# A change to a kernel

A Trainium2 kernel in raw Bass. Each change is traced through the code before it is run; then its result is given, and at the end why.

## The inputs

From the reference program:

~~~python
kernel_name = 'mk_xattn_seq_d1_seqx_r4_74084b'
_drawn_inputs = setup_inputs
def setup_inputs(seed: int=0):
    np.random.seed(seed)
    _w = jnp.asarray
    def _rec_inputs():
        import jax
        import jax.numpy as jnp
        _rk = jax.random.key(seed)
        x = -0.0002928 + 1 * jax.random.normal(jax.random.fold_in(_rk, 1), (2, 512, 256), jnp.float32)
        _lenS = 512 - jax.random.randint(jax.random.fold_in(_rk, 7), (2,), 0, max(1, 512 // 4) + 1, jnp.int32)
        _lenS2 = 1024 - jax.random.randint(jax.random.fold_in(_rk, 8), (2,), 0, max(1, 1024 // 4) + 1, jnp.int32)
        _ctx_1024P = jax.random.normal(jax.random.fold_in(_rk, 11), (2, 16, 256), jnp.float32)
        _ctx_1024c = jax.random.dirichlet(jax.random.fold_in(_rk, 511), 0.3 * jnp.ones((16,), jnp.float32), (2, 1024))
        _ctx_1024t = jnp.einsum('bsk,bkd->bsd', _ctx_1024c, _ctx_1024P)
        _ctx_1024t = _ctx_1024t * jax.lax.rsqrt(jnp.mean(jnp.square(_ctx_1024t)) + 1e-12) * 0.953939
        ctx_1024 = -1.39393e-06 + 0.999914 * (_ctx_1024t + 0.3 * jax.random.normal(jax.random.fold_in(_rk, 611), (2, 1024, 256), jnp.float32))
        return (x, ctx_1024)
    x, ctx_1024 = _rec_inputs()
    def _L0_xattn_setup():
        import jax, jax.numpy as jnp
        import numpy as np
        B, Q, KV = (2, 512, 512)
        D_MODEL = 256
        N_HEADS = 16
        D_KV = 64
        EPS = 1e-06
        key = jax.random.key(seed)
        ks = jax.random.split(key, 7)
        s = 0.02
        return {'hidden_states': jax.random.normal(ks[0], (B, Q, D_MODEL), jnp.float32), 'key_value_states': jax.random.normal(ks[1], (B, KV, D_MODEL), jnp.float32), 'wq': jax.random.normal(ks[2], (D_MODEL, N_HEADS * D_KV), jnp.float32) * s, 'wk': jax.random.normal(ks[3], (D_MODEL, N_HEADS * D_KV), jnp.float32) * s, 'wv': jax.random.normal(ks[4], (D_MODEL, N_HEADS * D_KV), jnp.float32) * s, 'wo': jax.random.normal(ks[5], (N_HEADS * D_KV, D_MODEL), jnp.float32) * s, 'norm_w': jnp.ones((D_MODEL,), jnp.float32)}
    _L0_xattn_all = _L0_xattn_setup()
    _L0_xattn_in = {k: v for k, v in _L0_xattn_all.items() if k in ('wq', 'wk', 'wv', 'wo', 'norm_w')}
    del _L0_xattn_all
    return {'x': x, 'ctx_1024': ctx_1024, 'L0_xattn_wq': _L0_xattn_in['wq'], 'L0_xattn_wk': _L0_xattn_in['wk'], 'L0_xattn_wv': _L0_xattn_in['wv'], 'L0_xattn_wo': _L0_xattn_in['wo'], 'L0_xattn_norm_w': _L0_xattn_in['norm_w']}
def setup_inputs(seed=0):
    import zlib
    import numpy as np
    out = dict(_drawn_inputs(seed))
    spreads = {'L0_xattn_norm_w': (1.0, 0.6)}
    factors = {}
    for name, (base, spread) in spreads.items():
        noise = np.random.default_rng([zlib.crc32(name.encode()), seed]).standard_normal(out[name].shape)
        drawn = base * np.exp(spread * noise) if base else spread * noise
        out[name] = jnp.asarray(drawn.astype(out[name].dtype))
    for name, factor in factors.items():
        out[name] = (out[name] * factor).astype(out[name].dtype)
    return out
~~~

## The kernel

This version passes the check below.

~~~python
import concourse.bass as bass
from concourse import mybir
from contextlib import ExitStack
def cross_attention_program(nc, x, ctx_in, wq, wk, wv, wo, norm_w, out):
    fp32 = mybir.dt.float32
    f32r = mybir.dt.float32r
    ALU = mybir.AluOpType
    ACT = mybir.ActivationFunctionType
    AX = mybir.AxisListType
    P = 128
    B, Q, D = x.shape
    KV = ctx_in.shape[1]
    INNER = wq.shape[1]
    DK = 64
    EPS = 1e-6
    NT = INNER // P
    NG = B * NT
    DC = D // P
    KT = KV // P
    QT = Q // P
    BANK = 512
    KH_ = KV // BANK
    NX = B * Q // P
    NC = B * KV // P
    NP = 4
    ROWS = 2 * QT
    NMAX = 2 * QT * KH_
    ctx = ExitStack()
    with ctx:
        def sb(name, shape, dt):
            return ctx.enter_context(nc.sbuf_tensor(name, shape, dt))
        def sem(name):
            return ctx.enter_context(nc.semaphore(name))
        cT = sb("cT", [P, 2, DC, B * KV], f32r)
        xT = sb("xT", [P, 2, DC, B * Q], f32r)
        wT = sb("w_split", [P, 2, 2, DC, P], f32r)
        kst = sb("k_stacks", [P, 2, 2, 2, KV], f32r)
        qst = sb("q_stacks", [P, 2, 2, 2, Q], f32r)
        khl = sb("k_split", [P, 2, KV], f32r)
        qhl = sb("q_split", [P, 2, Q], f32r)
        ctxT = sb("ctxT", [P, B, NT, Q], fp32)
        probs = sb("probs", [P, NP, 2, Q], fp32)
        vals = sb("vals", [P, 2, KT, P], fp32)
        wraw = sb("w_raw", [P, 2, DC, P], fp32)
        acc = sb("acc", [P, 2, Q], fp32)
        accp = sb("acc_pool", [P, 2, Q], fp32)
        rec = sb("rec", [P, Q], fp32)
        xres = sb("xres", [P, NX, D], fp32)
        wo_raw = sb("wo_raw", [P, NT, D], fp32)
        osb = sb("osb", [P, 4, D], fp32)
        mask = sb("mask", [ROWS, ROWS, P], fp32)
        ident = sb("ident", [P, P], fp32)
        ones = sb("ones", [P, DK], fp32)
        nw = sb("nw", [P, DC], fp32)
        ssq = sb("ssq", [P, NX], fp32)
        rstd = sb("rstd", [P, NX], fp32)
        half = sb("minus_half", [P, NX], fp32)
        mpart = sb("mpart", [P, 2 * QT, KH_], fp32)
        mcol = sb("mcol", [P, 2 * QT], fp32)
        v_dram = nc.dram_tensor("v_scratch", [B * KV, INNER], fp32, kind="Internal").ap()
        craw = ctxT[:, 0, :, :].rearrange("p a (b d) -> p (a b) d", d=D)
        xn = ctxT[:, 1, 0:NX * D // Q, :].rearrange("p a (b d) -> p (a b) d", d=D)
        wv_raw = probs[:, 0:2].rearrange("p s j q -> p s (j q)")
        stage = probs[:, 2:4].rearrange("p s j q -> p (s j) q")
        wv_hl = [kst[:, 1, i].rearrange("p j k -> p (j k)").rearrange("p (c n) -> p c n", c=DC)
                 for i in range(2)]
        wo_hl = xT[:].rearrange("p h c t -> p h (c t)").rearrange("p h (n d) -> p h n d", d=D)
        o0 = cT[:].rearrange("p h c t -> p h (c t)").rearrange("p h (n q) -> p h n q", q=Q)
        o1_hi = kst[:, 0].rearrange("p s j k -> p (s j k)").rearrange("p (n q) -> p n q", q=Q)
        o1_lo = [qst[:, 0].rearrange("p s j q -> p (s j) q"),
                 khl[:].rearrange("p h k -> p (h k)").rearrange("p (n q) -> p n q", q=Q)]
        def o_split(b, n):
            if b == 0:
                return o0[:, 0, n, :], o0[:, 1, n, :]
            return o1_hi[:, n, :], o1_lo[n // 4][:, n % 4, :]
        ps = ctx.enter_context(nc.psum_tensor("ps", [P, 8, BANK], fp32))
        S = [ps[:, 0:2, :], ps[:, 2:4, :]]
        PV = ps[:, 4, :]
        AUX = [ps[:, 5, :], ps[:, 6, :], ps[:, 7, :]]
        ld_x = sem("ld_x")
        ld_c = [sem(f"ld_c{i}") for i in range(4)]
        ld_nw = sem("ld_nw")
        ld_wv = sem("ld_wv")
        ld_wo = sem("ld_wo")
        ld_w = sem("ld_w")
        ld_v = [sem(f"ld_v{i}") for i in range(2)]
        st_v = [sem(f"st_v{i}") for i in range(4)]
        st_o = [sem(f"st_o{i}") for i in range(4)]
        const = sem("const")
        sq_done = sem("sq_done")
        ms_done = sem("ms_done")
        rstd_done = sem("rstd_done")
        xn_done = sem("xn_done")
        tr_ready = sem("tr_ready")
        tr_hi = sem("tr_hi")
        tr_lo = sem("tr_lo")
        wv_hi = sem("wv_hi")
        wv_lo = sem("wv_lo")
        w_hi = sem("w_hi")
        w_lo = sem("w_lo")
        v_ready = sem("v_ready")
        v_act = sem("v_act")
        v_dve = sem("v_dve")
        aux_ready = sem("aux_ready")
        aux_free = sem("aux_free")
        hi_done = sem("hi_done")
        st_j = [sem(f"st_j{j}") for j in range(2)]
        st_2 = sem("st_2")
        mcol_ready = sem("mcol_ready")
        s_ready = sem("s_ready")
        p_ready = sem("p_ready")
        pv_done = sem("pv_done")
        ctx_evac = sem("ctx_evac")
        norm_done = sem("norm_done")
        add_dve = sem("add_dve")
        add_pool = sem("add_pool")
        wo_hi = sem("wo_hi")
        wo_lo = sem("wo_lo")
        o_hi = sem("o_hi")
        o_lo = sem("o_lo")
        o_res = sem("o_res")
        zeroed = sem("zeroed")
        rows_k = sem("rows_k")
        rows_q = sem("rows_q")
        PLAN = [[],
                [("max", i) for i in range(0, 4)],
                [("max", i) for i in range(4, 7)] + [("den", 0)],
                [("k", 0), ("k", 1)],
                [("max", i) for i in range(7, 11)],
                [("max", i) for i in range(11, 16)],
                [("q", 0), ("maxT", 0)],
                []]
        PROJECTIONS = [("k", 0), ("k", 1), ("q", 0)]
        UNITS = [u for units in PLAN for u in units]
        PER = len(UNITS)
        def has(g, what):
            if not isinstance(g, int):
                return True
            return {"den": g >= 1, "k": g < NG - 2, "q": g < NG - 2, "max": g < NG - 1, "maxT": g < NG - 1}[what]
        def order(g):
            if g == -2:
                return PROJECTIONS
            if g == -1:
                return [("max", i) for i in range(NMAX)] + [("maxT", 0)] + PROJECTIONS
            return [u for u in UNITS if has(g, u[0])]
        def before(g):
            return sum(len(order(h)) for h in range(-2, g))
        def aux(g, what, i=0):
            if isinstance(g, int):
                n = before(g) + order(g).index((what, i))
                return AUX[n % 3], n
            n = before(2) - 2 * PER + UNITS.index((what, i))
            return AUX[n % 3], PER * g + n
        TAIL = before(NG - 1)
        def tail(i):
            return AUX[(TAIL + i) % 3], TAIL + i
        DEN_PREV, WO0, DEN_LAST, WO1 = 0, 1, 1 + QT, 2 + QT
        DENS_FREE = TAIL + 2
        def iterations(eng, body):
            body(0, 0, 0)
            body(1, 1, 0)
            with eng.Fori(1, NT - 2) as t:
                body(2 * t, 0, t)
                body(2 * t + 1, 1, t)
            body(NG - 4, 0, NT - 2)
            body(NG - 3, 1, NT - 2)
            body(NG - 2, 0, NT - 1)
            body(NG - 1, 1, NT - 1)
        def more_weights(t):
            return not isinstance(t, int) or t + 2 < NT
        def is_last(g):
            return isinstance(g, int) and g == NG - 1
        def is_first(g):
            return isinstance(g, int) and g == 0
        POOLED = 5
        POOL_ADDS = POOLED - 1
        DVE_ADDS = KT - POOLED
        STACKED = 4 * 16
        STACKED2 = 2 * 16
        block = ctx.enter_context(nc.Block())
        def w_columns(w, t):
            return w.rearrange("(c p) (n m) -> p c n m", p=P, m=P)[:, :, t, :]
        @block.sync
        def _(sp):
            def load_w(t):
                sp.dma_start(wraw[:, 0], w_columns(wq, t)).then_inc(ld_w, 16)
                sp.dma_start(wraw[:, 1], w_columns(wk, t)).then_inc(ld_w, 16)
            x_rows = x.rearrange("b (n p) d -> p (b n) d", p=P)
            c_rows = ctx_in.rearrange("b (n p) d -> p (b n) d", p=P)
            sp.dma_start(xres[:], x_rows).then_inc(ld_x, 16)
            for i in range(4):
                sp.dma_start(craw[:, 4 * i:4 * i + 4], c_rows[:, 4 * i:4 * i + 4]).then_inc(ld_c[i], 16)
            with nc.allow_non_contiguous_dma(reason="256 scales, one per partition and chunk"):
                sp.dma_start(nw[:], norm_w.rearrange("(c p) -> p c", p=P)).then_inc(ld_nw, 16)
            load_w(0)
            sp.dma_start(wv_raw, wv.rearrange("(c p) n -> p c n", p=P)).then_inc(ld_wv, 16)
            sp.dma_start(wo_raw[:], wo.rearrange("(n p) d -> p n d", p=P)).then_inc(ld_wo, 16)
            def stacks(g, r):
                def copy(dst, src, done):
                    sp.dma_start(dst.bitcast(fp32), src.bitcast(fp32)).then_inc(done, 16)
                sp.wait_ge(aux_free, aux(g, "k", 1)[1] + 1)
                for j in range(2):
                    rows = slice(DK * j, DK * j + DK)
                    copy(kst[0:DK, r, 0, j], khl[rows, 0], st_j[j])
                    copy(kst[DK:P, r, 0, j], khl[rows, 1], st_j[j])
                    if j == 0:
                        sp.wait_ge(aux_free, aux(g, "q")[1] + 1)
                    copy(qst[0:DK, r, :, j], qhl[rows], st_j[j])
                    copy(qst[DK:P, r, 0, j], qhl[rows, 0], st_j[j])
                for j in range(2):
                    copy(kst[0:DK, r, 1, j], khl[DK * j:DK * j + DK, 0], st_2)
            def load_v(g, r, t):
                src = v_dram.rearrange("(b k p) (n m) -> p b k n m", p=P, k=KT, m=P)[:, r, :, t, :]
                sp.dma_start(vals[:, r], src).then_inc(ld_v[r], 16)
            stacks(-2, 0)
            sp.wait_ge(w_lo, 1)
            load_w(1)
            v_rows = v_dram.rearrange("(n p) (h c) -> p n h c", p=P, c=BANK)
            for v in range(2 * NC):
                sp.wait_ge(v_act if v % 2 == 0 else v_dve, v // 2 + 1)
                sp.dma_start(v_rows[:, v % NC, v // NC], stage[:, v % 4]).then_inc(st_v[v % 4], 16)
            for i in range(4):
                sp.wait_ge(st_v[i], 16 * (2 * NC // 4))
            load_v(0, 0, 0)
            def body(g, r, t):
                if is_last(g):
                    return
                if is_first(g):
                    sp.wait_ge(v_ready, 2 * NC)
                else:
                    sp.wait_ge(s_ready, KT * g)
                stacks(g - 1, 1 - r)
                if not is_first(g):
                    sp.wait_ge(pv_done, KT * g)
                load_v(g + 1, 1 - r, t + r)
                if r == 0 and more_weights(t):
                    sp.wait_ge(w_lo, t + 2)
                    load_w(t + 2)
            iterations(sp, body)
            o_rows = out.rearrange("b (n p) d -> p (b n) d", p=P)
            for n in range(NX):
                sp.wait_ge(o_res, n + 1)
                sp.dma_start(o_rows[:, n], osb[:, n % 4]).then_inc(st_o[n % 4], 16)
            for i in range(4):
                sp.wait_ge(st_o[i], 16 * (NX // 4))
        @block.gpsimd
        def _(pool):
            nc.gpsimd.memset(ident[:], 0.0).then_inc(zeroed, 1)
            nc.gpsimd.memset(mask[:], 0.0).then_inc(zeroed, 1)
            pool.wait_ge(zeroed, 2)
            nc.gpsimd.affine_select(out=ident[:], in_=ident[:], compare_op=ALU.not_equal, fill=1.0, base=0,
                                    pattern=[[-1, P]], channel_multiplier=1).then_inc(const, 1)
            nc.gpsimd.affine_select(out=mask[:], in_=mask[:], compare_op=ALU.not_equal, fill=1.0, base=0,
                                    pattern=[[-1, ROWS], [0, P]], channel_multiplier=1).then_inc(const, 1)
            nc.gpsimd.memset(ones[:], 1.0).then_inc(const, 1)
            nc.gpsimd.memset(half[:], -0.5).then_inc(const, 1)
            pool.wait_ge(sq_done, NX)
            nc.gpsimd.tensor_scalar(rstd[:], ssq[:], 1.0 / D, EPS, ALU.mult, ALU.add).then_inc(ms_done, 1)
            pool.wait_ge(ms_done, 1)
            pool.wait_ge(const, 4)
            nc.gpsimd.tensor_tensor(rstd[:], rstd[:], half[:], ALU.pow).then_inc(rstd_done, 1)
            def body(g, r, t):
                pool.wait_ge(p_ready, KT * g + 2)
                if not is_first(g):
                    pool.wait_ge(add_dve, DVE_ADDS * g)
                nc.gpsimd.tensor_tensor(accp[:], probs[:, 0], probs[:, 1], ALU.add).then_inc(add_pool, 1)
                for s in range(2, POOLED):
                    pool.wait_ge(p_ready, KT * g + s + 1)
                    pool.wait_ge(add_pool, POOL_ADDS * g + s - 1)
                    nc.gpsimd.tensor_tensor(accp[:], accp[:], probs[:, s % NP], ALU.add).then_inc(add_pool, 1)
            iterations(pool, body)
        @block.scalar
        def _(act):
            act.wait_ge(ld_x, 16)
            for n in range(NX):
                nc.scalar.activation(xn[:, n], xres[:, n], ACT.Square,
                                     accum_out=ssq[:, n:n + 1]).then_inc(sq_done, 1)
            act.wait_ge(ld_wv, 16)
            nc.scalar.copy(wv_hl[0], wv_raw).then_inc(wv_hi, 1)
            def split_w_hi(t):
                act.wait_ge(ld_w, 32 * (t + 1))
                nc.scalar.copy(wT[:, 0], wraw[:]).then_inc(w_hi, 1)
            split_w_hi(0)
            for u in range(2 * NC // 4):
                grp, c = u // DC, u % DC
                act.wait_ge(tr_ready, u + 1)
                nc.scalar.copy(cT[:, 0, c, BANK * grp:BANK * grp + BANK], ps[:, u % 4, :]).then_inc(tr_hi, 1)
            act.wait_ge(ld_nw, 16)
            for u in range(2 * NX // 4):
                grp, c = u // DC, u % DC
                n = u + 2 * NC // 4
                act.wait_ge(tr_ready, n + 1)
                nc.scalar.activation(xT[:, 0, c, BANK * grp:BANK * grp + BANK], ps[:, n % 4, :], ACT.Copy,
                                     scale=nw[:, c:c + 1]).then_inc(tr_hi, 1)
            def hi(g, what, i=0):
                bank, u = aux(g, what, i)
                act.wait_ge(aux_ready, u + 1)
                if not (isinstance(g, int) and g == -2):
                    for j in range(2):
                        act.wait_ge(st_j[j], STACKED * (g + 2))
                    if what == "k":
                        act.wait_ge(st_2, STACKED2 * (g + 2))
                dst = khl[:, 0, BANK * i:BANK * i + BANK] if what == "k" else qhl[:, 0, :]
                nc.scalar.copy(dst, bank).then_inc(hi_done, 1)
            for what, i in PROJECTIONS:
                hi(-2, what, i)
            for v in range(0, 2 * NC, 2):
                act.wait_ge(v_ready, v + 1)
                if v >= 4:
                    act.wait_ge(st_v[v % 4], 16 * (v // 4))
                nc.scalar.copy(stage[:, v % 4], ps[:, v % 4, :]).then_inc(v_act, 1)
            for what, i in PROJECTIONS:
                hi(-1, what, i)
            split_w_hi(1)
            for i in range(4):
                act.wait_ge(st_v[i], 16 * (2 * NC // 4))
            def exp(g, s):
                act.wait_ge(s_ready, KT * g + s + 1)
                first = is_first(g)
                if s >= 4 or not first:
                    act.wait_ge(pv_done, KT * g + s - 3)
                prev = s - NP if s >= NP else s - NP + KT
                if s >= NP or not first:
                    h = g if s >= NP else g - 1
                    if prev < POOLED:
                        act.wait_ge(add_pool, POOL_ADDS * h + max(1, prev))
                    else:
                        act.wait_ge(add_dve, DVE_ADDS * h + max(1, prev - POOLED))
                nc.scalar.activation(probs[:, s % NP], S[s % 2], ACT.Exp).then_inc(p_ready, 1)
            def evacuate(g, r, t):
                act.wait_ge(pv_done, KT * g)
                nc.scalar.copy(ctxT[:, 1 - r, t + r - 1, :], PV).then_inc(ctx_evac, 1)
            def body(g, r, t):
                last = is_last(g)
                for s in range(KT):
                    exp(g, s)
                    if s == 0:
                        if not is_first(g):
                            evacuate(g, r, t)
                        if last:
                            act.wait_ge(ld_wo, 16)
                            nc.scalar.copy(wo_hl[:, 0], wo_raw[:]).then_inc(wo_hi, 1)
                    for what, i in PLAN[s]:
                        if what in ("k", "q") and has(g, what):
                            hi(g, what, i)
                    if s == 7 and r == 1 and more_weights(t):
                        split_w_hi(t + 2)
                    if s >= 3 and last:
                        for n in range((s - 3) * NT // 5, (s - 2) * NT // 5):
                            o_hi_split(0, n)
            def o_hi_split(b, n):
                act.wait_ge(norm_done, 2 * n + b + 1)
                nc.scalar.copy(o_split(b, n)[0], ctxT[:, b, n, :]).then_inc(o_hi, 1)
            iterations(act, body)
            for n in range(NT - 1):
                o_hi_split(1, n)
            evacuate(NG, 0, NT)
            o_hi_split(1, NT - 1)
        @block.vector
        def _(dve):
            def const_rows(r):
                nc.vector.memset(kst[DK:P, r, 1].bitcast(fp32), 0.0).then_inc(rows_k, 1)
                dve.wait_ge(rows_k, 1 + 2 * r)
                nc.vector.memset(kst[DK:DK + ROWS, r, 1].bitcast(fp32), -1.0).then_inc(rows_k, 1)
            const_rows(0)
            nc.vector.memset(qst[DK:P, :, 1].bitcast(fp32), 0.0).then_inc(rows_q, 1)
            dve.wait_ge(rstd_done, 1)
            for n in range(NX):
                nc.vector.tensor_scalar(xn[:, n], xres[:, n], rstd[:, n:n + 1], None, ALU.mult).then_inc(xn_done, 1)
            dve.wait_ge(wv_hi, 1)
            nc.vector.tensor_tensor(wv_hl[1], wv_raw, wv_hl[0].bitcast(fp32), ALU.subtract).then_inc(wv_lo, 1)
            def split_w_lo(t):
                dve.wait_ge(w_hi, t + 1)
                nc.vector.tensor_tensor(wT[:, 1], wraw[:], wT[:, 0].bitcast(fp32), ALU.subtract).then_inc(w_lo, 1)
            split_w_lo(0)
            for u in range(2 * NC // 4):
                grp, c = u // DC, u % DC
                cols = slice(BANK * grp, BANK * grp + BANK)
                dve.wait_ge(tr_hi, u + 1)
                nc.vector.tensor_tensor(cT[:, 1, c, cols], ps[:, u % 4, :], cT[:, 0, c, cols].bitcast(fp32),
                                        ALU.subtract).then_inc(tr_lo, 1)
            for u in range(2 * NX // 4):
                grp, c = u // DC, u % DC
                n = u + 2 * NC // 4
                cols = slice(BANK * grp, BANK * grp + BANK)
                dve.wait_ge(tr_hi, n + 1)
                nc.vector.scalar_tensor_tensor(out=xT[:, 1, c, cols], in0=ps[:, n % 4, :], scalar=nw[:, c:c + 1],
                                               in1=xT[:, 0, c, cols].bitcast(fp32), op0=ALU.mult,
                                               op1=ALU.subtract).then_inc(tr_lo, 1)
            def lo(g, what, i=0):
                bank, _ = aux(g, what, i)
                t = khl if what == "k" else qhl
                cols = slice(BANK * i, BANK * i + BANK)
                dve.wait_ge(hi_done, 3 * (g + 2) + PROJECTIONS.index((what, i)) + 1)
                nc.vector.tensor_tensor(t[:, 1, cols], bank, t[:, 0, cols].bitcast(fp32),
                                        ALU.subtract).then_inc(aux_free, 1)
            def reduce(g, i):
                bank, u = aux(g, "max", i)
                dve.wait_ge(aux_ready, u + 1)
                nc.vector.reduce_max(mpart[:, i // KH_, i % KH_:i % KH_ + 1], bank, AX.X).then_inc(aux_free, 1)
            def combine(g):
                dve.wait_ge(aux_free, aux(g, "max", NMAX - 1)[1] + 1)
                nc.vector.reduce_max(mcol[:], mpart[:], AX.X).then_inc(mcol_ready, 1)
            def spread(g, r):
                bank, u = aux(g, "maxT")
                dve.wait_ge(aux_ready, u + 1)
                dst = qst[DK:DK + ROWS, r, 1].rearrange("p j (n q) -> p (j n) q", q=P)
                src = bank[0:ROWS, 0:P].unsqueeze(1).to_broadcast([ROWS, ROWS, P])
                nc.vector.tensor_tensor(dst, src, mask[:], ALU.mult).then_inc(aux_free, 1)
            for what, i in PROJECTIONS:
                lo(-2, what, i)
            i = 0
            for v in range(2 * NC):
                if v >= NC and i < NMAX:
                    reduce(-1, i)
                    i += 1
                if v % 2 == 1:
                    dve.wait_ge(v_ready, v + 1)
                    if v >= 4:
                        dve.wait_ge(st_v[v % 4], 16 * (v // 4))
                    nc.vector.tensor_copy(stage[:, v % 4], ps[:, v % 4, :]).then_inc(v_dve, 1)
            combine(-1)
            dve.wait_ge(const, 4)
            dve.wait_ge(rows_q, 1)
            spread(-1, 0)
            for what, i in PROJECTIONS:
                lo(-1, what, i)
            split_w_lo(1)
            const_rows(1)
            def add(g, k):
                if k > 0:
                    dve.wait_ge(add_dve, DVE_ADDS * g + k)
                if k < DVE_ADDS - 1:
                    s = POOLED + 1 + k
                    dve.wait_ge(p_ready, KT * g + s + 1)
                    ins = acc[:] if k > 0 else probs[:, POOLED % NP], probs[:, s % NP]
                else:
                    dve.wait_ge(add_pool, POOL_ADDS * (g + 1))
                    ins = acc[:], accp[:]
                nc.vector.tensor_tensor(acc[:], ins[0], ins[1], ALU.add).then_inc(add_dve, 1)
            def normalise(g, unit, b, n):
                bank, u = unit
                dve.wait_ge(aux_ready, u + 1)
                nc.vector.reciprocal(rec[:], bank).then_inc(aux_free, 1)
                dve.wait_ge(ctx_evac, g)
                dve.wait_ge(aux_free, DENS_FREE if isinstance(g, int) and g == NG else u + 1)
                nc.vector.tensor_tensor(ctxT[:, b, n, :], ctxT[:, b, n, :], rec[:], ALU.mult).then_inc(norm_done, 1)
            def o_lo_split(b, n):
                dve.wait_ge(o_hi, b * NT + n + 1)
                h, l = o_split(b, n)
                nc.vector.tensor_tensor(l, ctxT[:, b, n, :], h.bitcast(fp32), ALU.subtract).then_inc(o_lo, 1)
            def residual(n, unit):
                bank, u = unit
                dve.wait_ge(aux_ready, u + 1)
                if n >= 4:
                    dve.wait_ge(st_o[n % 4], 16 * (n // 4))
                nc.vector.tensor_tensor(osb[:, n % 4], bank[:, 0:D], xres[:, n], ALU.add).then_inc(o_res, 1)
            def body(g, r, t):
                last = is_last(g)
                if not is_first(g):
                    add(g - 1, 1)
                    add(g - 1, 2)
                for s in range(KT):
                    for what, i in PLAN[s]:
                        if not has(g, what):
                            continue
                        if what == "max":
                            reduce(g, i)
                        elif what == "den":
                            normalise(g, tail(DEN_PREV) if last else aux(g, "den"), 1 - r, t + r - 1)
                        elif what == "maxT":
                            spread(g, 1 - r)
                        else:
                            lo(g, what, i)
                    if s == 3 and last:
                        dve.wait_ge(wo_hi, 1)
                        nc.vector.tensor_tensor(wo_hl[:, 1], wo_raw[:], wo_hl[:, 0].bitcast(fp32),
                                                ALU.subtract).then_inc(wo_lo, 1)
                    if s == 5:
                        if last:
                            for n in range(NT // 2):
                                o_lo_split(0, n)
                        else:
                            combine(g)
                if last:
                    for n in range(NT // 2, NT):
                        o_lo_split(0, n)
                add(g, 0)
                if r == 1 and more_weights(t):
                    split_w_lo(t + 2)
            iterations(dve, body)
            add(NG - 1, 1)
            add(NG - 1, 2)
            for n in range(QT):
                residual(n, tail(WO0 + n))
            for n in range(NT - 1):
                o_lo_split(1, n)
            normalise(NG, tail(DEN_LAST), 1, NT - 1)
            o_lo_split(1, NT - 1)
            for n in range(QT):
                residual(QT + n, tail(WO1 + n))
        @block.tensor
        def _(pe):
            mm = nc.tensor.matmul
            pe.wait_ge(const, 1)
            for u in range(2 * (NC + NX) // 4):
                if u < 2 * NC // 4:
                    src, grp, c = craw, u // DC, u % DC
                    pe.wait_ge(ld_c[grp], 16)
                else:
                    src, grp, c = xn, (u - 2 * NC // 4) // DC, u % DC
                    pe.wait_ge(xn_done, NX)
                if u >= 4:
                    pe.wait_ge(tr_lo, u - 3)
                for i in range(4):
                    last = nc.tensor.transpose(ps[:, u % 4, P * i:P * i + P],
                                               src[:, 4 * grp + i, P * c:P * c + P], ident[:])
                last.then_inc(tr_ready, 1)
            pe.wait_ge(tr_lo, 2 * (NC + NX) // 4)
            def aux_wait(u):
                if not (isinstance(u, int) and u < 3):
                    pe.wait_ge(aux_free, u - 2)
            def split_product(bank, lhs, rhs, chunks):
                terms = [(h, l, c) for c in range(chunks) for h, l in ((0, 0), (0, 1), (1, 0))]
                for i, (h, l, c) in enumerate(terms):
                    last = mm(bank, lhs(h, c), rhs(l, c), start=(i == 0), stop=(i == len(terms) - 1))
                return last
            def project(g, what, i, b):
                bank, u = aux(g, what, i)
                aux_wait(u)
                m = 1 if what == "k" else 0
                src, col = (cT, KV * b + BANK * i) if what == "k" else (xT, Q * b)
                split_product(bank, lambda h, c: wT[:, h, m, c], lambda h, c: src[:, h, c, col:col + BANK],
                              DC).then_inc(aux_ready, 1)
            def approx_scores(g, r, i):
                bank, u = aux(g, "max", i)
                j, q, k = i // (QT * KH_), i // KH_ % QT, i % KH_
                aux_wait(u)
                mm(bank, qst[:, r, 0, j, P * q:P * q + P], kst[:, r, 0, j, BANK * k:BANK * k + BANK],
                   start=True, stop=True).then_inc(aux_ready, 1)
            def max_rows(g):
                bank, u = aux(g, "maxT")
                pe.wait_ge(mcol_ready, g + 2)
                aux_wait(u)
                nc.tensor.transpose(bank[0:ROWS, 0:P], mcol[:], ident[:]).then_inc(aux_ready, 1)
            def scores(g, r, s):
                buf = S[s % 2]
                if not (is_first(g) and s < 2):
                    pe.wait_ge(p_ready, KT * g + s - 1)
                keys = slice(P * s, P * s + P)
                for j in range(2):
                    mm(buf[:, j], kst[:, r, 0, j, keys], qst[:, r, 0, j], start=True, stop=False)
                if s == 0:
                    pe.wait_ge(aux_free, aux(g - 1, "maxT")[1] + 1)
                    pe.wait_ge(st_2, STACKED2 * (g + 1))
                    if is_first(g):
                        pe.wait_ge(rows_k, 2)
                    if isinstance(g, int) and g == 1:
                        pe.wait_ge(rows_k, 4)
                for j in range(2):
                    last = mm(buf[:, j], kst[:, r, 1, j, keys], qst[:, r, 1, j], start=False, stop=True)
                last.then_inc(s_ready, 1)
            def values(g, r, s, t):
                pe.wait_ge(p_ready, KT * g + s + 1)
                if s == 0:
                    pe.wait_ge(ld_v[r], 16 * (t + 1))
                    if not is_first(g):
                        pe.wait_ge(ctx_evac, g)
                for j in range(2):
                    rows = slice(DK * j, DK * j + DK)
                    last = mm(PV[rows, :], vals[:, r, s, rows], probs[:, s % NP, j],
                              start=(s == 0), stop=(s == KT - 1))
                last.then_inc(pv_done, 1)
            def denominators(g, unit):
                bank, u = unit
                pe.wait_ge(add_dve, DVE_ADDS * g)
                if isinstance(g, int) and g == NG:
                    tail_wait(DEN_LAST)
                else:
                    aux_wait(u)
                for j in range(2):
                    last = mm(bank[DK * j:DK * j + DK, :], ones[:], acc[:, j], start=True, stop=True)
                last.then_inc(aux_ready, 1)
            def tail_wait(i):
                if i - 3 <= DEN_PREV:
                    pe.wait_ge(aux_free, TAIL + i - 2)
                elif i - 3 == DEN_LAST:
                    pe.wait_ge(aux_free, DENS_FREE)
                else:
                    pe.wait_ge(o_res, i - 3 - WO0 + 1 - (i - 3 > DEN_LAST))
            def output(b, n, i):
                bank, _ = tail(i)
                tail_wait(i)
                rows = slice(P * n, P * n + P)
                split_product(bank[:, 0:D], lambda h, c: o_split(b, c)[h][:, rows], lambda l, c: wo_hl[:, l, c],
                              NT).then_inc(aux_ready, 1)
            pe.wait_ge(w_lo, 1)
            for what, i in PROJECTIONS:
                project(-2, what, i, 0)
            pe.wait_ge(wv_lo, 1)
            i = 0
            for v in range(2 * NC):
                if v >= 4:
                    pe.wait_ge(v_act if v % 2 == 0 else v_dve, (v - 4) // 2 + 1)
                rows = slice(P * (v % NC), P * (v % NC) + P)
                cols = slice(BANK * (v // NC), BANK * (v // NC) + BANK)
                split_product(ps[:, v % 4, :], lambda h, c: cT[:, h, c, rows], lambda l, c: wv_hl[l][:, c, cols],
                              DC).then_inc(v_ready, 1)
                if v >= NC and i < NMAX:
                    if i % (NMAX // 2) == 0:
                        pe.wait_ge(st_j[2 * i // NMAX], STACKED)
                    approx_scores(-1, 0, i)
                    i += 1
            max_rows(-1)
            for what, i in PROJECTIONS:
                project(-1, what, i, 1)
            pe.wait_ge(v_act, NC)
            pe.wait_ge(v_dve, NC)
            def body(g, r, t):
                last = is_last(g)
                for s in range(KT):
                    scores(g, r, s)
                    if s > 0:
                        values(g, r, s - 1, t)
                    elif not is_first(g):
                        values(g - 1, 1 - r, KT - 1, t + r - 1)
                    for what, i in PLAN[s]:
                        if not has(g, what):
                            continue
                        if what == "max":
                            if i % (NMAX // 2) == 0:
                                pe.wait_ge(st_j[2 * i // NMAX], STACKED * (g + 2))
                            approx_scores(g, 1 - r, i)
                        elif what == "maxT":
                            max_rows(g)
                        elif what == "den":
                            denominators(g, tail(DEN_PREV) if last else aux(g, "den"))
                        else:
                            pe.wait_ge(w_lo, t + 2)
                            project(g, what, i, r)
            iterations(pe, body)
            values(NG - 1, 1, KT - 1, NT - 1)
            pe.wait_ge(wo_lo, 1)
            pe.wait_ge(o_lo, NT)
            for n in range(QT):
                output(0, n, WO0 + n)
            denominators(NG, tail(DEN_LAST))
            pe.wait_ge(o_lo, 2 * NT)
            for n in range(QT):
                output(1, n, WO1 + n)
_INS = ['x', 'ctx_1024', 'L0_xattn_wq', 'L0_xattn_wk', 'L0_xattn_wv', 'L0_xattn_wo', 'L0_xattn_norm_w']
def kernel(**inputs):
    import numpy as _np
    import concourse.bacc as _bacc
    from concourse import mybir as _mybir
    from concourse.bass_utils import run_bass_kernel_spmd as _run
    nc = _bacc.Bacc("TRN2", target_bir_lowering=False, num_devices=1)
    arrays, args = {}, []
    for name in _INS:
        a = _np.ascontiguousarray(inputs[name])
        arrays[f"in_{name}"] = a
        args.append(nc.dram_tensor(f"in_{name}", a.shape, _mybir.dt.from_np(a.dtype), kind="ExternalInput").ap())
    args.append(nc.dram_tensor("out_0", tuple(inputs['x'].shape), _mybir.dt.float32, kind="ExternalOutput").ap())
    cross_attention_program(nc, *args)
    r = _run(nc, [arrays], core_ids=[0])
    return r.results[0]["out_0"]
~~~

## The check

Each version is built for the chip and then run in the instruction-level simulator with its race detector on. The run must end, and the outputs must be finite and agree with the reference within bounds. A version can fail by a data race, a semaphore race, a deadlock, NaN or inf, wrong values, a read of memory that it has not written, or a refusal by the build. The simulator fills memory that was never written with NaN and refuses most reads of bytes that still belong to an earlier tile.

## Change 1, to the kernel above

~~~diff
--- before.py
+++ after.py
@@ -120,16 +120,19 @@
         o_lo = sem("o_lo")
         o_res = sem("o_res")
         zeroed = sem("zeroed")
-        rows_k = sem("rows_k")
+        rows_k0 = sem("rows_k0")
+        rows_k1 = sem("rows_k1")
         rows_q = sem("rows_q")
-        PLAN = [[],
-                [("max", i) for i in range(0, 4)],
-                [("max", i) for i in range(4, 7)] + [("den", 0)],
-                [("k", 0), ("k", 1)],
-                [("max", i) for i in range(7, 11)],
-                [("max", i) for i in range(11, 16)],
-                [("q", 0), ("maxT", 0)],
-                []]
+        PLAN = [
+            [], [],
+            [("max", 0), ("max", 1)], [("max", 2), ("max", 3)],
+            [("max", 4), ("max", 5)], [("max", 6), ("den", 0)],
+            [("k", 0)], [("k", 1)],
+            [("max", 7), ("max", 8)], [("max", 9), ("max", 10)],
+            [("max", 11), ("max", 12)], [("max", 13), ("max", 14)],
+            [("max", 15)], [("q", 0)],
+            [("maxT", 0)], [],
+        ]
         PROJECTIONS = [("k", 0), ("k", 1), ("q", 0)]
         UNITS = [u for units in PLAN for u in units]
         PER = len(UNITS)
@@ -154,7 +157,8 @@
         TAIL = before(NG - 1)
         def tail(i):
             return AUX[(TAIL + i) % 3], TAIL + i
-        DEN_PREV, WO0, DEN_LAST, WO1 = 0, 1, 1 + QT, 2 + QT
+        DEN_PREV, WO0, DEN_LAST = 0, 1, 3
+        TAIL_UNITS = 1 + NX + 1
         DENS_FREE = TAIL + 2
         def iterations(eng, body):
             body(0, 0, 0)
@@ -168,6 +172,8 @@
             body(NG - 1, 1, NT - 1)
         def more_weights(t):
             return not isinstance(t, int) or t + 2 < NT
+        def is_int(g, n):
+            return isinstance(g, int) and g == n
         def is_last(g):
             return isinstance(g, int) and g == NG - 1
         def is_first(g):
@@ -176,6 +182,7 @@
         POOL_ADDS = POOLED - 1
         DVE_ADDS = KT - POOLED
         STACKED = 4 * 16
+        SPLITS = [(0, n) for n in range(NT)] + [(1, n) for n in range(NT - 1)]
         STACKED2 = 2 * 16
         block = ctx.enter_context(nc.Block())
         def w_columns(w, t):
@@ -259,6 +266,11 @@
             pool.wait_ge(ms_done, 1)
             pool.wait_ge(const, 4)
             nc.gpsimd.tensor_tensor(rstd[:], rstd[:], half[:], ALU.pow).then_inc(rstd_done, 1)
+            pool.wait_ge(v_ready, 2 * NC)
+            nc.gpsimd.memset(kst[DK:P, 1, 1].bitcast(fp32), 0.0).then_inc(rows_k1, 1)
+            pool.wait_ge(rows_k1, 1)
+            nc.gpsimd.memset(kst[DK:DK + ROWS, 1, 1].bitcast(fp32), -1.0).then_inc(rows_k1, 1)
+            pool.wait_ge(rows_k1, 2)
             def body(g, r, t):
                 pool.wait_ge(p_ready, KT * g + 2)
                 if not is_first(g):
@@ -275,12 +287,9 @@
             for n in range(NX):
                 nc.scalar.activation(xn[:, n], xres[:, n], ACT.Square,
                                      accum_out=ssq[:, n:n + 1]).then_inc(sq_done, 1)
-            act.wait_ge(ld_wv, 16)
-            nc.scalar.copy(wv_hl[0], wv_raw).then_inc(wv_hi, 1)
             def split_w_hi(t):
                 act.wait_ge(ld_w, 32 * (t + 1))
                 nc.scalar.copy(wT[:, 0], wraw[:]).then_inc(w_hi, 1)
-            split_w_hi(0)
             for u in range(2 * NC // 4):
                 grp, c = u // DC, u % DC
                 act.wait_ge(tr_ready, u + 1)
@@ -292,6 +301,10 @@
                 act.wait_ge(tr_ready, n + 1)
                 nc.scalar.activation(xT[:, 0, c, BANK * grp:BANK * grp + BANK], ps[:, n % 4, :], ACT.Copy,
                                      scale=nw[:, c:c + 1]).then_inc(tr_hi, 1)
+            split_w_hi(0)
+            act.wait_ge(ld_wv, 16)
+            for c in range(DC):
+                nc.scalar.copy(wv_hl[0][:, c], wv_raw[:, c]).then_inc(wv_hi, 1)
             def hi(g, what, i=0):
                 bank, u = aux(g, what, i)
                 act.wait_ge(aux_ready, u + 1)
@@ -337,48 +350,43 @@
                     if s == 0:
                         if not is_first(g):
                             evacuate(g, r, t)
-                        if last:
+                        if is_int(g, NG - 2):
                             act.wait_ge(ld_wo, 16)
                             nc.scalar.copy(wo_hl[:, 0], wo_raw[:]).then_inc(wo_hi, 1)
-                    for what, i in PLAN[s]:
+                    for what, i in PLAN[2 * s] + PLAN[2 * s + 1]:
                         if what in ("k", "q") and has(g, what):
                             hi(g, what, i)
                     if s == 7 and r == 1 and more_weights(t):
                         split_w_hi(t + 2)
-                    if s >= 3 and last:
-                        for n in range((s - 3) * NT // 5, (s - 2) * NT // 5):
-                            o_hi_split(0, n)
+                    if last and s >= 2:
+                        for b, n in SPLITS[3 * (s - 2):3 * (s - 1)]:
+                            o_hi_split(b, n)
             def o_hi_split(b, n):
                 act.wait_ge(norm_done, 2 * n + b + 1)
                 nc.scalar.copy(o_split(b, n)[0], ctxT[:, b, n, :]).then_inc(o_hi, 1)
             iterations(act, body)
-            for n in range(NT - 1):
-                o_hi_split(1, n)
             evacuate(NG, 0, NT)
             o_hi_split(1, NT - 1)
         @block.vector
         def _(dve):
-            def const_rows(r):
-                nc.vector.memset(kst[DK:P, r, 1].bitcast(fp32), 0.0).then_inc(rows_k, 1)
-                dve.wait_ge(rows_k, 1 + 2 * r)
-                nc.vector.memset(kst[DK:DK + ROWS, r, 1].bitcast(fp32), -1.0).then_inc(rows_k, 1)
-            const_rows(0)
+            nc.vector.memset(kst[DK:P, 0, 1].bitcast(fp32), 0.0).then_inc(rows_k0, 1)
+            dve.wait_ge(rows_k0, 1)
+            nc.vector.memset(kst[DK:DK + ROWS, 0, 1].bitcast(fp32), -1.0).then_inc(rows_k0, 1)
             nc.vector.memset(qst[DK:P, :, 1].bitcast(fp32), 0.0).then_inc(rows_q, 1)
-            dve.wait_ge(rstd_done, 1)
-            for n in range(NX):
-                nc.vector.tensor_scalar(xn[:, n], xres[:, n], rstd[:, n:n + 1], None, ALU.mult).then_inc(xn_done, 1)
-            dve.wait_ge(wv_hi, 1)
-            nc.vector.tensor_tensor(wv_hl[1], wv_raw, wv_hl[0].bitcast(fp32), ALU.subtract).then_inc(wv_lo, 1)
             def split_w_lo(t):
                 dve.wait_ge(w_hi, t + 1)
                 nc.vector.tensor_tensor(wT[:, 1], wraw[:], wT[:, 0].bitcast(fp32), ALU.subtract).then_inc(w_lo, 1)
-            split_w_lo(0)
             for u in range(2 * NC // 4):
                 grp, c = u // DC, u % DC
                 cols = slice(BANK * grp, BANK * grp + BANK)
                 dve.wait_ge(tr_hi, u + 1)
                 nc.vector.tensor_tensor(cT[:, 1, c, cols], ps[:, u % 4, :], cT[:, 0, c, cols].bitcast(fp32),
                                         ALU.subtract).then_inc(tr_lo, 1)
+                if u == 3:
+                    dve.wait_ge(rstd_done, 1)
+                    for n in range(NX):
+                        nc.vector.tensor_scalar(xn[:, n], xres[:, n], rstd[:, n:n + 1], None,
+                                                ALU.mult).then_inc(xn_done, 1)
             for u in range(2 * NX // 4):
                 grp, c = u // DC, u % DC
                 n = u + 2 * NC // 4
@@ -387,6 +395,13 @@
                 nc.vector.scalar_tensor_tensor(out=xT[:, 1, c, cols], in0=ps[:, n % 4, :], scalar=nw[:, c:c + 1],
                                                in1=xT[:, 0, c, cols].bitcast(fp32), op0=ALU.mult,
                                                op1=ALU.subtract).then_inc(tr_lo, 1)
+            split_w_lo(0)
+            def split_wv_lo():
+                for c in range(DC):
+                    dve.wait_ge(wv_hi, c + 1)
+                    nc.vector.tensor_tensor(wv_hl[1][:, c], wv_raw[:, c], wv_hl[0][:, c].bitcast(fp32),
+                                            ALU.subtract).then_inc(wv_lo, 1)
+            split_wv_lo()
             def lo(g, what, i=0):
                 bank, _ = aux(g, what, i)
                 t = khl if what == "k" else qhl
@@ -426,7 +441,6 @@
             for what, i in PROJECTIONS:
                 lo(-1, what, i)
             split_w_lo(1)
-            const_rows(1)
             def add(g, k):
                 if k > 0:
                     dve.wait_ge(add_dve, DVE_ADDS * g + k)
@@ -461,44 +475,40 @@
                     add(g - 1, 1)
                     add(g - 1, 2)
                 for s in range(KT):
-                    for what, i in PLAN[s]:
+                    for what, i in PLAN[2 * s] + PLAN[2 * s + 1]:
                         if not has(g, what):
                             continue
                         if what == "max":
                             reduce(g, i)
+                            if i == NMAX - 1:
+                                combine(g)
                         elif what == "den":
                             normalise(g, tail(DEN_PREV) if last else aux(g, "den"), 1 - r, t + r - 1)
                         elif what == "maxT":
                             spread(g, 1 - r)
                         else:
                             lo(g, what, i)
-                    if s == 3 and last:
+                    if s == 3 and is_int(g, NG - 2):
                         dve.wait_ge(wo_hi, 1)
                         nc.vector.tensor_tensor(wo_hl[:, 1], wo_raw[:], wo_hl[:, 0].bitcast(fp32),
                                                 ALU.subtract).then_inc(wo_lo, 1)
-                    if s == 5:
-                        if last:
-                            for n in range(NT // 2):
-                                o_lo_split(0, n)
-                        else:
-                            combine(g)
-                if last:
-                    for n in range(NT // 2, NT):
-                        o_lo_split(0, n)
+                    if last and s == 3:
+                        for n in range(NT):
+                            o_lo_split(0, n)
+                        for n in range(NT - 1):
+                            o_lo_split(1, n)
                 add(g, 0)
                 if r == 1 and more_weights(t):
                     split_w_lo(t + 2)
             iterations(dve, body)
             add(NG - 1, 1)
             add(NG - 1, 2)
-            for n in range(QT):
-                residual(n, tail(WO0 + n))
-            for n in range(NT - 1):
-                o_lo_split(1, n)
-            normalise(NG, tail(DEN_LAST), 1, NT - 1)
-            o_lo_split(1, NT - 1)
-            for n in range(QT):
-                residual(QT + n, tail(WO1 + n))
+            for i in range(WO0, TAIL_UNITS):
+                if i == DEN_LAST:
+                    normalise(NG, tail(i), 1, NT - 1)
+                    o_lo_split(1, NT - 1)
+                else:
+                    residual(i - WO0 - (i > DEN_LAST), tail(i))
         @block.tensor
         def _(pe):
             mm = nc.tensor.matmul
@@ -554,9 +564,9 @@
                     pe.wait_ge(aux_free, aux(g - 1, "maxT")[1] + 1)
                     pe.wait_ge(st_2, STACKED2 * (g + 1))
                     if is_first(g):
-                        pe.wait_ge(rows_k, 2)
+                        pe.wait_ge(rows_k0, 2)
                     if isinstance(g, int) and g == 1:
-                        pe.wait_ge(rows_k, 4)
+                        pe.wait_ge(rows_k1, 2)
                 for j in range(2):
                     last = mm(buf[:, j], kst[:, r, 1, j, keys], qst[:, r, 1, j], start=False, stop=True)
                 last.then_inc(s_ready, 1)
@@ -588,16 +598,16 @@
                     pe.wait_ge(aux_free, DENS_FREE)
                 else:
                     pe.wait_ge(o_res, i - 3 - WO0 + 1 - (i - 3 > DEN_LAST))
-            def output(b, n, i):
+            def output(n, i):
                 bank, _ = tail(i)
                 tail_wait(i)
-                rows = slice(P * n, P * n + P)
+                b, rows = n // QT, slice(P * (n % QT), P * (n % QT) + P)
                 split_product(bank[:, 0:D], lambda h, c: o_split(b, c)[h][:, rows], lambda l, c: wo_hl[:, l, c],
                               NT).then_inc(aux_ready, 1)
             pe.wait_ge(w_lo, 1)
             for what, i in PROJECTIONS:
                 project(-2, what, i, 0)
-            pe.wait_ge(wv_lo, 1)
+            pe.wait_ge(wv_lo, DC)
             i = 0
             for v in range(2 * NC):
                 if v >= 4:
@@ -617,14 +627,8 @@
             pe.wait_ge(v_act, NC)
             pe.wait_ge(v_dve, NC)
             def body(g, r, t):
-                last = is_last(g)
-                for s in range(KT):
-                    scores(g, r, s)
-                    if s > 0:
-                        values(g, r, s - 1, t)
-                    elif not is_first(g):
-                        values(g - 1, 1 - r, KT - 1, t + r - 1)
-                    for what, i in PLAN[s]:
+                def units(todo):
+                    for what, i in todo:
                         if not has(g, what):
                             continue
                         if what == "max":
@@ -634,20 +638,30 @@
                         elif what == "maxT":
                             max_rows(g)
                         elif what == "den":
-                            denominators(g, tail(DEN_PREV) if last else aux(g, "den"))
+                            denominators(g, tail(DEN_PREV) if is_last(g) else aux(g, "den"))
                         else:
                             pe.wait_ge(w_lo, t + 2)
                             project(g, what, i, r)
+                for s in range(KT):
+                    scores(g, r, s)
+                    units(PLAN[2 * s])
+                    if s > 0:
+                        values(g, r, s - 1, t)
+                    elif not is_first(g):
+                        values(g - 1, 1 - r, KT - 1, t + r - 1)
+                    units(PLAN[2 * s + 1])
             iterations(pe, body)
             values(NG - 1, 1, KT - 1, NT - 1)
             pe.wait_ge(wo_lo, 1)
             pe.wait_ge(o_lo, NT)
-            for n in range(QT):
-                output(0, n, WO0 + n)
-            denominators(NG, tail(DEN_LAST))
-            pe.wait_ge(o_lo, 2 * NT)
-            for n in range(QT):
-                output(1, n, WO1 + n)
+            for i in range(WO0, TAIL_UNITS):
+                if i == DEN_LAST:
+                    denominators(NG, tail(i))
+                    continue
+                n = i - WO0 - (i > DEN_LAST)
+                if n == QT:
+                    pe.wait_ge(o_lo, 2 * NT)
+                output(n, i)
 _INS = ['x', 'ctx_1024', 'L0_xattn_wq', 'L0_xattn_wk', 'L0_xattn_wv', 'L0_xattn_wo', 'L0_xattn_norm_w']
 def kernel(**inputs):
     import numpy as _np
~~~

### Trace

1. Hunks in order.
 - `rows_k` splits into `rows_k0` and `rows_k1`; `PLAN` goes to 16 half-slots.
 - Tail: `DEN_LAST` 5 becomes 3, `TAIL_UNITS` = 10. `is_int` and `SPLITS` (15 pairs) are new.
 - Pool memsets `kst[DK:P,1,1]` and its -1 rows after `v_ready`.
 - ACT: the wv and w(0) hi splits move behind the transposes, wv in two pieces. The wo hi copy moves to g=14, and o hi splits run at g=15, s>=2.
 - DVE: `const_rows` goes; the xn scaling moves to u==3; lo splits of w and wv move; `combine` follows max 15; wo lo goes to g=14; all 15 o lo splits run at s==3; the tail loop is merged.
 - PE: `rows_k0`/`rows_k1` waits, `wv_lo` at DC, units around `values`, merged tail.

2. Sizes: NT=8, NG=16, KT=8, QT=4, NX=8, NC=16, NMAX=16, DC=2. Flattened `PLAN` is max0-6, den, k0, k1, max7-15, q, maxT: the old order, PER=21. 21 is a multiple of 3, so the loop's bank choice by `n % 3` stays valid.

3. Preamble: can the xn move stall? At u==3 DVE has already incremented `tr_lo` to 4, then waits `rstd_done`. That needs Pool after `sq_done` 8, which ACT issues first. PE at u=7 needs `tr_lo` 4; at u=8 it needs `xn_done` 8 and `tr_lo` 5. ACT goes on by `tr_ready`. The Square output in xn is ordered before the scaling through `sq_done` and `rstd_done`. No cycle.

4. Weights: ACT runs `split_w_hi(0)`, then two wv copies (`wv_hi` 1, 2). DVE waits `w_hi` 1, then `wv_hi` c+1. PE waits `w_lo` 1, then `wv_lo` 2 before v=0. `wv_hl[i][:, c]` is 1024 of the 2048 columns of `kst[:,1,i]`, and `wv_raw[:, c]` matches. The SP reload of wraw still waits `w_lo` 1. Closed.

5. Is the Pool memset over `wv_hl[1]` safe? `pool.wait_ge(v_ready, 2 * NC)` is 32, carried by the final V product; PE matmuls complete in program order per the Trainium skill (TensorE page), so every reader is done. The DVE writer came before through `wv_lo`. SP writes stack 1 of slot 1 only on partitions 0-63, the memset on 64-127. The two memsets overlap on Pool and are separated by `rows_k1` 1. PE waits `rows_k1` 2 at g==1, its first stack-1 read of slot 1; approximate scores read only stack 0. Both operands are SBUF fp32 views, so no PSUM touches Pool. Slot 0 has the same shape through `rows_k0` 2 at g==0.

6. Middle trip, possible cycle through units placed ahead of `values`. At s=4, max8 precedes values(3) and needs k0 freed. DVE `lo` needs `hi_done`, given by ACT after exp(3). exp(3) needs scores(3), `pv_done` 8g and the second DVE add of g-1, which DVE issues at its body start. None needs values(3). At s=7, maxT precedes values(6); it needs `mcol_ready`, from `combine` after max15, and max14 freed. Both were supplied at s=5 and s=6. q at s=6 sits after values(5), which needs exp(5); ACT exp(6) needs only values(2) and scores(6). Next, scores(g+1,0) waits for `spread`, whose predecessor lo(q) is satisfied. No cycle.

7. den at s=2 sits after values(1). `add_dve` 3g comes from the DVE body start, and `ctx_evac` g from ACT at s=0. `values(g,0)` at s=1 still waits `ctx_evac`, so bank 4 is not rewritten under the copy. `mcol` is rewritten only after the previous spread saw its transpose finish.

8. wo split at g=14: does anything still read `xT`? `has` allows q only for g<14; q(13) lies before scores(14,0), and ACT has passed both `aux_ready` for q(13) and `s_ready` for that score. DVE follows by `wo_hi`. wo_raw was waited by `ld_wo`. Closed.

9. Earlier o splits at g=15: `SPLITS` slices are 0:3 at s=2, then 3:6, 6:9, 9:12, and 12:15 at s=6; s=7 is empty. All 15 occur, and `o_hi` counts match `b * NT + n + 1`. (0,7) is element 7, at s=4, needing `norm_done` 15 from DVE's s=2. (1,0) needs 2, (1,6) needs 14.

10. Does DVE blocking at s==3 until `o_hi` 15 starve ACT? exp(15,4..6) need `add_pool` 61, 61, 62; Pool at g=15 needs `add_dve` 45, given at body start. exp(15,1..3) need 43, 43, 44. PE at g=15 has only den, and its scores and values follow p_ready. ACT reaches s=6 without add(15,0). It closes.

11. Aliases overwritten early: `o1_hi` is `kst[:,0]` and `o1_lo` is `qst[:,0]` or `khl`. Iteration 15 uses slot 1. Slot 0's last reads are scores(14,7), before the `s_ready` ACT saw. `khl` is last read by the stack DMAs issued in SP body 14; PE waited their `st_j` 64*16 in the max units of g=14 and `st_2` 32*16 at scores(15,0). ACT waited a later `s_ready`, and DVE waits `o_hi`. cT's last reader is k(13). No unordered access.

12. Tail: units 1 and 2 give n=0,1; 3 is the denominator; 4..9 give n=2..7, the same in PE and DVE. Waits: i=1, 2, 3 need `aux_free` TAIL-1, TAIL, TAIL+1. i=4, 5 need `o_res` 1, 2. i=6 needs TAIL+2, which is `DENS_FREE`. i=7, 8, 9 need `o_res` 3, 4, 5, matching the users of units 4, 5, 6. n==4 waits `o_lo` 16, fed by DVE after normalise(16), ahead of residual 2. `denominators(NG)` needs `add_dve` 48, issued before the tail. ACT's evacuate(16) needs `pv_done` 128. SP stores in n order against `o_res` n+1. `o_split(b, c)` uses b = n // 4, covering both batches.

13. Weighing: no count or address is left open. The riskiest new access is DVE writing `khl` during g=15; it is closed by the `st_j` and `st_2` waits ahead of the scores ACT follows. Next is the long DVE stall at s==3, closed by `add_dve` 45 at body start. The forecast is a clean run with matching values.

Verdict before the run: it passes the check (chance of passing: 88 in 100).

### Result

The version passed the check.

## Why change 1 passed

A near version failed with a data race:

~~~text
RaceCondition: Serialization hazard (Pool instruction with Q7 core 0 writing SBUF partitions 64-79 then Pool instruction with Q7 core 4 writing SBUF partitions 64-79): the earlier instruction is Pool instruction #15 and engine Pool is only synchronized with Pool instructions through #14 when the current instruction issues; two Q7 cores both reading, or both writing, the same 16 SBUF partitions at the same time can corrupt data and hang the Pool engine (seen on trn2 hardware). Make the Pool engine wait for the earlier instruction's completion before it issues the current one.
Earlier instruction:
[cut]
~~~

From that version to this one:

~~~diff
--- before.py
+++ after.py
@@ -271,4 +271,5 @@
             pool.wait_ge(rows_k1, 1)
             nc.gpsimd.memset(kst[DK:DK + ROWS, 1, 1].bitcast(fp32), -1.0).then_inc(rows_k1, 1)
+            pool.wait_ge(rows_k1, 2)
             def body(g, r, t):
                 pool.wait_ge(p_ready, KT * g + 2)
~~~

The easiest place to break is the seam between the moved memsets and the Pool loop. `nc.gpsimd.memset(kst[DK:DK + ROWS, 1, 1].bitcast(fp32), -1.0)` starts at partition 64, so by the settled core count core 0 writes partitions in 64-79 (64-71, since `ROWS` is 8). The next Pool compute instruction, `nc.gpsimd.tensor_tensor(accp[:], probs[:, 0], probs[:, 1], ALU.add)`, starts at partition 0, so core 4 writes 64-79. The buffers differ, but the message's rule forbids two cores writing the same 16 partitions at once.

The line that orders them is `pool.wait_ge(rows_k1, 2)`. The near version lacks only that line, and its message names core 0 and then core 4 on partitions 64-79. This pair is the likely one, as the message's listing is cut. The loop's `p_ready` wait does not wait for this memset: at `g == 0`, PE waits `rows_k0`, and `rows_k1` first matters to it at `g == 1`.

On the other side, the `pow` on `rstd` is finished before the first memset through `rstd_done`, `xn_done` and then `v_ready` at 32. The two memsets are separated by `pool.wait_ge(rows_k1, 1)`. The Trainium skill (GPSIMD page) likewise says that consecutive Pool instructions are no barrier between cores.

The trace in hindsight. The real seam was missed. Step 5 checked who else touches `kst` and the wait at `rows_k1` 1, but not which core serves partition 64, nor `pool.wait_ge(rows_k1, 2)` before the first `accp` add. Steps 6 and 9 to 12 carried the rest, on deadlock, aliases and tail counts.

Step 6 is false in "ACT exp(6) needs only values(2) and scores(6)": `prev` is 2, so it also waits `add_pool` at 4g+2. Pool meets that from `p_ready` 8g+3 and `add_dve` 3g, so no cycle follows.

The pass agrees with the closed doubts on the khl alias and the DVE stall at `s == 3` in the simulator. A chip run is not run.

To carry over. When work moves onto the Pool engine with an operand that starts at a nonzero partition, map its cores from that start and check for a completion wait between it and each neighbouring Pool instruction, even where the buffers differ.
